# Moving the element output of the ScalarE row-sum activations from SBUF to spare PSUM columns

A Trainium2 kernel in raw Bass, reviewed for correctness before it was run.

## The reference

~~~python
import numpy as np
import jax
import jax.numpy as jnp
def _softmax(x, axis=-1):
    return jax.nn.softmax(x, axis=axis)
def _gelu(x):
    return jax.nn.gelu(x, approximate=True)
def _silu(x):
    return jax.nn.silu(x)
def _sigmoid(x):
    return jax.nn.sigmoid(x)
def _layernorm(x, axis=-1, eps=1e-05):
    m = jnp.mean(x, axis=axis, keepdims=True)
    v = jnp.var(x, axis=axis, keepdims=True)
    return (x - m) / jnp.sqrt(v + eps)
def _scatter_add(tgt, idx, src, axis=0):
    return tgt.at[idx].add(src)
def _segment_sum(src, seg, n):
    return jax.ops.segment_sum(src, seg, n)
kernel_name = 'mk_dlrm_tower_d1_rec_r8_7e560a'
def setup_inputs(seed: int=0):
    np.random.seed(seed)
    _w = jnp.asarray
    def _rec_inputs():
        import jax
        import jax.numpy as jnp
        _tk = jax.random.key(seed)
        dense_ctx = jax.random.normal(jax.random.fold_in(_tk, 190), (512, 16), jnp.float32)
        ids = jnp.stack([jax.random.randint(jax.random.fold_in(_tk, 200 + f), (512,), 0, v, jnp.int32) for f, v in enumerate([1250, 12500, 125000, 12500, 1000, 1250, 1000, 1000, 1250, 12500, 12500, 1250, 12500, 125000, 1000, 125000, 1000, 12500, 1000, 12500, 1000, 12500, 1250, 1250, 1000, 1250, 1000, 1250, 1000, 1250, 1000, 1000])], axis=1)
        tbl_0 = 0.05 * jax.random.normal(jax.random.fold_in(_tk, 500 + 0), (1250, 64), jnp.float32)
        tbl_1 = 0.05 * jax.random.normal(jax.random.fold_in(_tk, 500 + 1), (12500, 64), jnp.float32)
        tbl_2 = 0.05 * jax.random.normal(jax.random.fold_in(_tk, 500 + 2), (125000, 64), jnp.float32)
        tbl_3 = 0.05 * jax.random.normal(jax.random.fold_in(_tk, 500 + 3), (12500, 64), jnp.float32)
        tbl_4 = 0.05 * jax.random.normal(jax.random.fold_in(_tk, 500 + 4), (1000, 64), jnp.float32)
        tbl_5 = 0.05 * jax.random.normal(jax.random.fold_in(_tk, 500 + 5), (1250, 64), jnp.float32)
        tbl_6 = 0.05 * jax.random.normal(jax.random.fold_in(_tk, 500 + 6), (1000, 64), jnp.float32)
        tbl_7 = 0.05 * jax.random.normal(jax.random.fold_in(_tk, 500 + 7), (1000, 64), jnp.float32)
        tbl_8 = 0.05 * jax.random.normal(jax.random.fold_in(_tk, 500 + 8), (1250, 64), jnp.float32)
        tbl_9 = 0.05 * jax.random.normal(jax.random.fold_in(_tk, 500 + 9), (12500, 64), jnp.float32)
        tbl_10 = 0.05 * jax.random.normal(jax.random.fold_in(_tk, 500 + 10), (12500, 64), jnp.float32)
        tbl_11 = 0.05 * jax.random.normal(jax.random.fold_in(_tk, 500 + 11), (1250, 64), jnp.float32)
        tbl_12 = 0.05 * jax.random.normal(jax.random.fold_in(_tk, 500 + 12), (12500, 64), jnp.float32)
        tbl_13 = 0.05 * jax.random.normal(jax.random.fold_in(_tk, 500 + 13), (125000, 64), jnp.float32)
        tbl_14 = 0.05 * jax.random.normal(jax.random.fold_in(_tk, 500 + 14), (1000, 64), jnp.float32)
        tbl_15 = 0.05 * jax.random.normal(jax.random.fold_in(_tk, 500 + 15), (125000, 64), jnp.float32)
        tbl_16 = 0.05 * jax.random.normal(jax.random.fold_in(_tk, 500 + 16), (1000, 64), jnp.float32)
        tbl_17 = 0.05 * jax.random.normal(jax.random.fold_in(_tk, 500 + 17), (12500, 64), jnp.float32)
        tbl_18 = 0.05 * jax.random.normal(jax.random.fold_in(_tk, 500 + 18), (1000, 64), jnp.float32)
        tbl_19 = 0.05 * jax.random.normal(jax.random.fold_in(_tk, 500 + 19), (12500, 64), jnp.float32)
        tbl_20 = 0.05 * jax.random.normal(jax.random.fold_in(_tk, 500 + 20), (1000, 64), jnp.float32)
        tbl_21 = 0.05 * jax.random.normal(jax.random.fold_in(_tk, 500 + 21), (12500, 64), jnp.float32)
        tbl_22 = 0.05 * jax.random.normal(jax.random.fold_in(_tk, 500 + 22), (1250, 64), jnp.float32)
        tbl_23 = 0.05 * jax.random.normal(jax.random.fold_in(_tk, 500 + 23), (1250, 64), jnp.float32)
        tbl_24 = 0.05 * jax.random.normal(jax.random.fold_in(_tk, 500 + 24), (1000, 64), jnp.float32)
        tbl_25 = 0.05 * jax.random.normal(jax.random.fold_in(_tk, 500 + 25), (1250, 64), jnp.float32)
        tbl_26 = 0.05 * jax.random.normal(jax.random.fold_in(_tk, 500 + 26), (1000, 64), jnp.float32)
        tbl_27 = 0.05 * jax.random.normal(jax.random.fold_in(_tk, 500 + 27), (1250, 64), jnp.float32)
        tbl_28 = 0.05 * jax.random.normal(jax.random.fold_in(_tk, 500 + 28), (1000, 64), jnp.float32)
        tbl_29 = 0.05 * jax.random.normal(jax.random.fold_in(_tk, 500 + 29), (1250, 64), jnp.float32)
        tbl_30 = 0.05 * jax.random.normal(jax.random.fold_in(_tk, 500 + 30), (1000, 64), jnp.float32)
        tbl_31 = 0.05 * jax.random.normal(jax.random.fold_in(_tk, 500 + 31), (1000, 64), jnp.float32)
        _rk = jax.random.fold_in(_tk, 7)
        W_top1 = 0.0441942 * jax.random.normal(jax.random.fold_in(_tk, 801), (512, 512), jnp.float32)
        W_top2 = 0.0441942 * jax.random.normal(jax.random.fold_in(_tk, 802), (512, 256), jnp.float32)
        W_top3 = 0.0625 * jax.random.normal(jax.random.fold_in(_tk, 803), (256, 1), jnp.float32)
        b_top1 = jnp.zeros((512,), jnp.float32)
        b_top2 = jnp.zeros((256,), jnp.float32)
        return (dense_ctx, ids, tbl_0, tbl_1, tbl_2, tbl_3, tbl_4, tbl_5, tbl_6, tbl_7, tbl_8, tbl_9, tbl_10, tbl_11, tbl_12, tbl_13, tbl_14, tbl_15, tbl_16, tbl_17, tbl_18, tbl_19, tbl_20, tbl_21, tbl_22, tbl_23, tbl_24, tbl_25, tbl_26, tbl_27, tbl_28, tbl_29, tbl_30, tbl_31, W_top1, b_top1, W_top2, b_top2, W_top3)
    dense_ctx, ids, tbl_0, tbl_1, tbl_2, tbl_3, tbl_4, tbl_5, tbl_6, tbl_7, tbl_8, tbl_9, tbl_10, tbl_11, tbl_12, tbl_13, tbl_14, tbl_15, tbl_16, tbl_17, tbl_18, tbl_19, tbl_20, tbl_21, tbl_22, tbl_23, tbl_24, tbl_25, tbl_26, tbl_27, tbl_28, tbl_29, tbl_30, tbl_31, W_top1, b_top1, W_top2, b_top2, W_top3 = _rec_inputs()
    def _L0_rec_setup():
        import jax, jax.numpy as jnp
        import numpy as np
        key = jax.random.key(seed)
        k1, k2 = jax.random.split(key)
        B, F, D = (512, 32, 64)
        P = F * (F - 1) // 2
        x = jax.random.normal(k1, (B, F, D), dtype=jnp.float32)
        W = jax.random.normal(k2, (P, D, D), dtype=jnp.float32) * (1.0 / np.sqrt(D))
        return {'x': x, 'W': W}
    _L0_rec_all = _L0_rec_setup()
    _L0_rec_in = {k: v for k, v in _L0_rec_all.items() if k in ('W',)}
    del _L0_rec_all
    return {'dense_ctx': dense_ctx, 'ids': ids, 'tbl_0': tbl_0, 'tbl_1': tbl_1, 'tbl_2': tbl_2, 'tbl_3': tbl_3, 'tbl_4': tbl_4, 'tbl_5': tbl_5, 'tbl_6': tbl_6, 'tbl_7': tbl_7, 'tbl_8': tbl_8, 'tbl_9': tbl_9, 'tbl_10': tbl_10, 'tbl_11': tbl_11, 'tbl_12': tbl_12, 'tbl_13': tbl_13, 'tbl_14': tbl_14, 'tbl_15': tbl_15, 'tbl_16': tbl_16, 'tbl_17': tbl_17, 'tbl_18': tbl_18, 'tbl_19': tbl_19, 'tbl_20': tbl_20, 'tbl_21': tbl_21, 'tbl_22': tbl_22, 'tbl_23': tbl_23, 'tbl_24': tbl_24, 'tbl_25': tbl_25, 'tbl_26': tbl_26, 'tbl_27': tbl_27, 'tbl_28': tbl_28, 'tbl_29': tbl_29, 'tbl_30': tbl_30, 'tbl_31': tbl_31, 'W_top1': W_top1, 'b_top1': b_top1, 'W_top2': W_top2, 'b_top2': b_top2, 'W_top3': W_top3, 'L0_rec_W': _L0_rec_in['W']}
def reference(dense_ctx, ids, tbl_0, tbl_1, tbl_2, tbl_3, tbl_4, tbl_5, tbl_6, tbl_7, tbl_8, tbl_9, tbl_10, tbl_11, tbl_12, tbl_13, tbl_14, tbl_15, tbl_16, tbl_17, tbl_18, tbl_19, tbl_20, tbl_21, tbl_22, tbl_23, tbl_24, tbl_25, tbl_26, tbl_27, tbl_28, tbl_29, tbl_30, tbl_31, W_top1, b_top1, W_top2, b_top2, W_top3, L0_rec_W):
    import jax
    import jax.numpy as jnp
    def _L0_rec_ref(x, W):
        import jax, jax.numpy as jnp
        import numpy as np
        F = x.shape[1]
        idx_i, idx_j = np.triu_indices(F, k=1)
        xi = x[:, idx_i, :]
        xj = x[:, idx_j, :]
        left = jnp.einsum('bpd,pde->bpe', xi, W)
        out = jnp.sum(left * xj, axis=-1)
        return out
    e = jnp.stack([tbl_0[ids[:, 0]], tbl_1[ids[:, 1]], tbl_2[ids[:, 2]], tbl_3[ids[:, 3]], tbl_4[ids[:, 4]], tbl_5[ids[:, 5]], tbl_6[ids[:, 6]], tbl_7[ids[:, 7]], tbl_8[ids[:, 8]], tbl_9[ids[:, 9]], tbl_10[ids[:, 10]], tbl_11[ids[:, 11]], tbl_12[ids[:, 12]], tbl_13[ids[:, 13]], tbl_14[ids[:, 14]], tbl_15[ids[:, 15]], tbl_16[ids[:, 16]], tbl_17[ids[:, 17]], tbl_18[ids[:, 18]], tbl_19[ids[:, 19]], tbl_20[ids[:, 20]], tbl_21[ids[:, 21]], tbl_22[ids[:, 22]], tbl_23[ids[:, 23]], tbl_24[ids[:, 24]], tbl_25[ids[:, 25]], tbl_26[ids[:, 26]], tbl_27[ids[:, 27]], tbl_28[ids[:, 28]], tbl_29[ids[:, 29]], tbl_30[ids[:, 30]], tbl_31[ids[:, 31]]], axis=1)
    z = _L0_rec_ref(e, L0_rec_W)
    z = z.reshape(z.shape[0], -1)
    h = jnp.concatenate([z, dense_ctx], axis=1)
    h = jnp.maximum(h @ W_top1 + b_top1, 0.0)
    h = jnp.maximum(h @ W_top2 + b_top2, 0.0)
    y = h @ W_top3
    return y
_drawn_inputs = setup_inputs
def setup_inputs(seed=0):
    import zlib
    import numpy as np
    out = dict(_drawn_inputs(seed))
    spreads = {'b_top1': (0.0, 0.1), 'b_top2': (0.0, 0.1)}
    factors = {}
    for name, (base, spread) in spreads.items():
        noise = np.random.default_rng([zlib.crc32(name.encode()), seed]).standard_normal(out[name].shape)
        drawn = base * np.exp(spread * noise) if base else spread * noise
        out[name] = jnp.asarray(drawn.astype(out[name].dtype))
    for name, factor in factors.items():
        out[name] = (out[name] * factor).astype(out[name].dtype)
    return out
~~~

## The kernel before

This version passed the check below.

~~~python
from contextlib import ExitStack
import numpy as np
import concourse.bass as bass
from concourse import mybir
ALU = mybir.AluOpType
ACT = mybir.ActivationFunctionType
AXIS = mybir.AxisListType
F32 = mybir.dt.float32
I32 = mybir.dt.int32
U32 = mybir.dt.uint32
B, F, D = 512, 32, 64
P = 128
H1, H2 = 512, 256
BT = B // P
NP = F // 2
BANK = 512
GU = 4
PARTS = BT
PB = P
HOT_FIELDS = [4, 6, 7, 14, 16, 18, 20, 24]
FIELDS = [f for f in range(F) if f not in HOT_FIELDS] + HOT_FIELDS
HOT_FROM = NP - len(HOT_FIELDS) // 2
HOT_ROWS, HOT_PER = 1000, 8
HOT_P = HOT_ROWS // HOT_PER
def units(n, *ms):
    return [(n, m) for m in ms]
GROUPS = [
    units(1, 0, None) + units(2, 0, 1),
    units(3, 0, 1, 2, None),
    units(14, 0, 1, 2, 3),
    units(15, 0, 1, 2, 3),
    units(4, 0, 1, 2, 3),
    units(5, 0, 1, 2, 3),
    units(5, 4, None) + units(6, 4, 5),
    units(6, 0, 1, 2, 3),
    units(7, 4, 5, 6, None),
    units(7, 0, 1, 2, 3),
    units(14, 4, 5, 6, 7),
    units(15, 4, 5, 6, 7),
    units(8, 0, 1, 2, 3),
    units(8, 4, 5, 6, 7),
    units(9, 0, 1, 2, 3),
    units(9, 4, 5, 6, 7),
    units(10, 0, 1, 2, 3),
    units(9, 8, None) + units(10, 8, 9),
    units(10, 4, 5, 6, 7),
    units(11, 8, 9, 10, None),
    units(11, 0, 1, 2, 3),
    units(11, 4, 5, 6, 7),
    units(14, 8, 9, 10, 11),
    units(15, 8, 9, 10, 11),
    units(12, 0, 1, 2, 3),
    units(12, 4, 5, 6, 7),
    units(12, 8, 9, 10, 11),
    units(13, 0, 1, 2, 3),
    units(13, 4, 5, 6, 7),
    units(13, 8, 9, 10, 11),
    units(13, 12, None) + units(14, 12, 13),
    units(15, 12, 13, 14, None),
]
NG = len(GROUPS)
ORDER = [
    "t1 h14 h15 h12 2A h13 t4 3A 31C 30C 24A t5 4A t0 28A t6 t3 t8 t7 t2 7C 0C t9 13D t10 12A 10C 6C 18C 5A 8C r4 "
    "s0.13 t11 27C 22A 21A 11C 16C 14C r4 23A 17C 25C 1C 29A 20C r4 26A 19C +t12-15 9A 15D +t4-7 s0.15",
    "11C 31C 8C r4 4A t0-3 2A 3A 6C 28A r1 f0 22A t8-11 7C 26A z0 15C 27C 14C r4 5A 23A 17C 20C 30C 0C r4 12A 10C "
    "24A 19C 25C 16C r4 9A 13C +t0-3 1C +t12-15 21A 18D 29A +t4-7 s1.18",
    "10C 30C r4 28A 3A 31C 25C r2 f1 z1 5A t8-11 23A 2A 27D a0.0 22A 14C 7C 19C 9A 16C r4 s2.27 13P 21A 18C a0.2 "
    "24A 15D 26A 1C 11C 20C r4 s2.15 0C 12A 17C 8C 6C r4 4A +t12-15 29A +t8-11",
    "23A t4-7 21A 19C 10P a0.1 t0-3 29A 15P 31C 1C 17C r4 26A 14P 2A 20P a0.3 4A 3A 27P 9A f2 5A 7D 13D s3.7 z2 "
    "b0 11P 12A a1.0 28A a1.1 22A c0 24A 30C a1.3 0C a1.2 18P 25P 8C 16D s3.13 b1 6C r4 s3.16 c1",
    "r4 f3 z3 a2.0 a2.1 a2.2 a2.3 b2 c2",
]
def steps():
    out = []
    for part, line in enumerate(ORDER):
        for word in line.split():
            at = part + word.count("+")
            kind, rest = word.lstrip("+")[0], word.lstrip("+")[1:]
            if kind == "h":
                out.append(("hot", at, int(rest)))
            elif kind == "t":
                ends = [int(n) for n in rest.split("-")]
                out.append(("turn", at, ends[0], ends[-1] - ends[0] + 1))
            elif kind == "r":
                out.append(("reduce", int(rest)))
            elif kind == "s":
                out.append(("sum",) + tuple(int(n) for n in rest.split(".")))
            elif kind == "f":
                out.append(("fold", int(rest)))
            elif kind == "z":
                out.append(("z", int(rest)))
            elif kind == "a":
                out.append(("l1",) + tuple(int(k) for k in rest.split(".")))
            elif kind in "bc":
                out.append((f"l{2 + (kind == 'c')}", int(rest)))
            else:
                out.append(("main", at, int(word[:-1]), word[-1]))
    return out
STEPS = steps()
WAY = {step[1:3]: step[3] for step in STEPS if step[0] == "main"}
SEQ = [step[:3] if step[0] == "main" else step for step in STEPS if step[0] not in ("reduce", "sum", "fold", "z")]
SLOT = {item: i for i, item in enumerate(SEQ)}
TURN_OF = {(item[1], item[2] + i): item for item in SEQ if item[0] == "turn" for i in range(item[3])}
TURN_OF.update({item[1:]: item for item in SEQ if item[0] == "hot"})
MAINS = [item[1:] for item in SEQ if item[0] == "main"]
GOES = {way: [at for at in MAINS if WAY[at] == way] for way in "CADP"}
HALVED = [at for at in MAINS if WAY[at] in "PQ"]
DVE_SUMS = [step[1:] for step in STEPS if step[0] == "sum"]
COLS_TO = [sum(p <= part for p, _ in GOES["C"]) for part in range(PARTS)]
NACT = len(GOES["A"]) // PARTS
ACT_GROUPS = [g for part, g in GOES["A"] if part == 0]
W_ORDER = [g for part, g in MAINS if part == 0]
GATHERS = [[0, 1, 2, 3, 4, 5, 6, 7, 8, 9, 10, 11], [2, 12, 7, 13, 15, 14, 3, 6, 5, 4, 10, 1, 0, 8, 11, 9], [6, 2, 4, 3, 15,
           1, 12, 13, 0, 14, 7, 5, 10, 8, 11, 9], [10, 2, 9, 4, 0, 15, 6, 13, 12, 14, 11, 8, 5, 7, 3, 1]]
INSIDE = [g for g in range(NG) if any(m is None for _, m in GROUPS[g])]
FIRST = ACT_GROUPS + [g for g in range(NG) if g not in ACT_GROUPS + INSIDE][:16 - NACT]
SECOND = [g for g in range(NG) if g not in FIRST]
PLACE = {g: (c, q) for c, gs in enumerate([FIRST, SECOND]) for q, g in enumerate(gs)}
NZ = 4
def z_place(g, half, i, o):
    c, q = PLACE[g]
    return 32 * (2 * (i % 2) + half) + 2 * q + o, 2 * c + i // 2
FOLDED = [[k for k in range(NZ) if any(WAY[part, g] != "C" and PLACE[g][0] == k // 2 for g in range(NG))]
          for part in range(PARTS)]
LEFT_BUFS = 3
COL_BUFS = 8
ACT_BUFS = 6
DVE_BUFS = 2
POOL_BUFS = 2
ROW_BUFS = 2
SPANS = [slice(0, 2 * PB), slice(2 * PB, 3 * PB), slice(3 * PB, 4 * PB)]
def moving_of(unit, half):
    n, m = unit
    if m is None:
        return n - 1 + half
    return n
def moved(n, m):
    return [n - 1, n] if m is None else [n]
def pair_index(i, j):
    return i * F - i * (i + 1) // 2 + (j - i - 1)
def runs(group):
    out = []
    for i, (n, m) in enumerate(group):
        if m is not None and out and out[-1][3] == n and out[-1][2] is not None:
            out[-1][1] += 1
        else:
            out.append([i, 1, m, n])
    return out
def build(nc, a):
    ctx = ExitStack()
    with ctx:
        def sb(name, shape, dt=F32):
            return ctx.enter_context(nc.sbuf_tensor(name, shape, dt))
        def sem(name):
            return ctx.enter_context(nc.semaphore(name))
        ident = sb("ident", [P, P])
        selector = sb("selector", [P, 62])
        ids = sb("ids", [P, BT, F], I32)
        rows = sb("rows", [P, ROW_BUFS, NP, 2, D])
        xt = sb("xt", [P, 2, NP, PB])
        w = sb("w", [P, NG, GU, P])
        prod_col = sb("prod_col", [P, COL_BUFS, 2, GU, PB])
        prod_act = sb("prod_act", [P, ACT_BUFS, 16, D])
        prod_dve = sb("prod_dve", [P, DVE_BUFS, 16, D])
        dense = sb("dense", [P, 2, B])
        sums = sb("sums", [P, 2, NZ * P])
        prod_pool = sb("prod_pool", [P, POOL_BUFS, 16, D])
        z = sb("z", [P, NZ, B])
        w1 = sb("w1", [P, NZ, H1])
        w2 = sb("w2", [P, H1 // P, H2])
        w3 = sb("w3", [P, H2 // P])
        b1 = sb("b1", [P, H1 // P])
        b2 = sb("b2", [P, H2 // P])
        h1 = sb("h1", [P, H1 // P, 2 * PB])
        h2 = sb("h2", [P, H2 // P, 2 * PB])
        y = sb("y", [1, B])
        row_no = sb("row_no", [HOT_P, HOT_PER], I32)
        row_cast = sb("row_cast", [HOT_P, HOT_PER])
        hot_ids = sb("hot_ids", [P, len(HOT_FIELDS)], I32)
        hot_cast = sb("hot_cast", [P, len(HOT_FIELDS)])
        hot = prod_col[:HOT_P].rearrange("p c h u b -> p (c h u b)").rearrange("p (f k b) -> p f k b", k=HOT_PER, b=PB)
        hot_tables = [t[:HOT_P, i, :].rearrange("p (k d) -> p k d", d=D) for t in (z, w1) for i in range(NZ)]
        left = ctx.enter_context(nc.psum_tensor("left", [P, LEFT_BUFS, 2 * BANK], F32))
        zsum = ctx.enter_context(nc.psum_tensor("zsum", [P, BANK], F32))
        acc = ctx.enter_context(nc.psum_tensor("acc", [P, BANK], F32))
        ids_loaded = sem("ids_loaded")
        hot_ids_loaded = sem("hot_ids_loaded")
        tables_loaded = [sem(f"tables_loaded{n}") for n in range(HOT_FROM, NP)]
        row_no_ready = sem("row_no_ready")
        hot_casts = sem("hot_casts")
        ids_spread = sem("ids_spread")
        hot_made = sem("hot_made")
        rows_loaded = [[sem(f"rows_loaded{s}_{n}") for n in range(NP)] for s in range(ROW_BUFS)]
        w_loaded = [sem(f"w_loaded{c}") for c in range(NG)]
        dense_zero = sem("dense_zero")
        dense_loaded = sem("dense_loaded")
        mlp_loaded = sem("mlp_loaded")
        ident_zero = sem("ident_zero")
        ident_ready = sem("ident_ready")
        selector_zero = sem("selector_zero")
        selector_ready = sem("selector_ready")
        left_done = sem("left_done")
        left_taken = sem("left_taken")
        reduce_done = sem("reduce_done")
        act_added = sem("act_added")
        act_summed = sem("act_summed")
        dve_summed = sem("dve_summed")
        pool_halved = sem("pool_halved")
        pool_summed = sem("pool_summed")
        sums_zero = sem("sums_zero")
        folded = sem("folded")
        z_done = sem("z_done")
        y_stored = sem("y_stored")
        def cols(part):
            return slice(PB * part, PB * part + PB)
        def slot(item):
            return left[:, SLOT[item] % LEFT_BUFS, :]
        def spread(i):
            return (zsum, acc)[i // 4][:HOT_P, PB * (i % 4):PB * (i % 4) + PB]
        def sums_of(part, g):
            c, q = PLACE[g]
            a = sums[:, part % 2, 2 * P * c:2 * P * c + 2 * P]
            return a.rearrange("p (u h r) -> p h u r", u=GU, h=2)[:, :, :, 2 * q:2 * q + 2]
        def gathers(part, n):
            return sum(p % ROW_BUFS == part % ROW_BUFS for p in range(part + 1)) - (
                n >= HOT_FROM and part % ROW_BUFS == 0)
        def count(order, part):
            return sum(p <= part for p, _ in order)
        def summed(part, g):
            way = WAY[part, g]
            if way == "A":
                return act_added, GOES["A"].index((part, g)) + 1
            if way == "P":
                return pool_summed, GOES["P"].index((part, g)) + 1
            return dve_summed, DVE_SUMS.index((part, g)) + 1
        block = ctx.enter_context(nc.Block())
        @block.sync
        def _(sp):
            sp.dma_start(hot_ids[:], a["hot_ids"]).then_inc(hot_ids_loaded, 16)
            sp.dma_start(ids[:], a["ids"].rearrange("(t p) f -> p t f", p=P)).then_inc(ids_loaded, 16)
            for i, f in enumerate(HOT_FIELDS):
                sp.dma_start(hot_tables[i], a[f"tbl_{f}"].rearrange("(p k) d -> p k d", k=HOT_PER)
                             ).then_inc(tables_loaded[i // 2], 16)
            for k, g in enumerate(W_ORDER):
                if k >= 10:
                    sp.wait_ge(rows_loaded[0][GATHERS[0][min((k - 10) // 2 + 1, HOT_FROM - 1)]], 32)
                sp.dma_start(w[:, g, :, :], a["pair_w"][g]).then_inc(w_loaded[g], 16)
            sp.wait_ge(dense_zero, 1)
            for r, u in a["dense_rows"]:
                k = a["dense_rows"].index((r, u))
                sp.dma_start(dense[r:r + 1, u, :], a["dense_t"][k:k + 1, :]).then_inc(dense_loaded, 16)
            sp.wait_ge(left_taken, max(SLOT[item] for item in SEQ if item[0] == "hot") + 1)
            for dst, name in ((w1, "w_top1"), (w2, "w_top2"), (w3, "w_top3"), (b1, "b_top1"), (b2, "b_top2")):
                sp.dma_start(dst[:], a[name]).then_inc(mlp_loaded, 16)
            for i, span in enumerate(SPANS):
                sp.wait_ge(left_taken, SLOT["l3", i] + 1)
                sp.dma_start(a["out"][span, :].rearrange("b o -> o b"), y[:, span]).then_inc(y_stored, 16)
            sp.wait_ge(y_stored, 16 * len(SPANS))
        @block.gpsimd
        def _(pool):
            pool.memset(ident[:], 0.0).then_inc(ident_zero, 1)
            pool.wait_ge(ident_zero, 1)
            pool.affine_select(out=ident[:], in_=ident[:], compare_op=ALU.not_equal, fill=1.0, base=0,
                               pattern=[[-1, P]], channel_multiplier=1).then_inc(ident_ready, 1)
            pool.iota(row_no[:], pattern=[[1, HOT_PER]], base=0, channel_multiplier=HOT_PER).then_inc(row_no_ready, 1)
            pool.wait_ge(ids_loaded, 16)
            for part in range(PARTS):
                if part >= ROW_BUFS:
                    pool.wait_ge(left_taken, max(SLOT["main", part - ROW_BUFS, g] for g in range(NG)) + 1)
                for n in GATHERS[part]:
                    for h in range(2):
                        f = FIELDS[2 * n + h]
                        pool.indirect_dma_start(
                            out=rows[:, part % ROW_BUFS, n, h, :], out_offset=None,
                            in_=a[f"tbl_{f}"],
                            in_offset=bass.IndirectOffsetOnAxis(ap=ids[:, part, f:f + 1].bitcast(U32), axis=0),
                        ).then_inc(rows_loaded[part % ROW_BUFS][n], 16)
            if HALVED:
                pool.wait_ge(sums_zero, 1)
            halved = 0
            for i, (part, g) in enumerate(HALVED):
                pool.wait_ge(left_taken, SLOT["main", part, g] + 1)
                prod = prod_pool[:, i % POOL_BUFS, :, :]
                width = D // 2
                while width > (1 if WAY[part, g] == "P" else D // 8):
                    pool.tensor_tensor(prod[:, :, :width], prod[:, :, :width], prod[:, :, width:2 * width], ALU.add
                                       ).then_inc(pool_halved, 1)
                    halved += 1
                    if width > D // 4 or WAY[part, g] == "P":
                        pool.wait_ge(pool_halved, halved)
                    width //= 2
                if WAY[part, g] == "P":
                    if part >= 2:
                        pool.wait_ge(folded, part - 1)
                    last = prod.rearrange("p (h u o) d -> p h u o d", h=2, o=2)
                    pool.tensor_tensor(sums_of(part, g), last[:, :, :, :, 0], last[:, :, :, :, 1], ALU.add
                                       ).then_inc(pool_summed, 1)
        @block.scalar
        def _(act):
            act.wait_ge(sums_zero, 1)
            act.wait_ge(hot_made, len(HOT_FIELDS))
            for part in range(PARTS):
                if part:
                    act.wait_ge(act_summed, part)
                for j, g in enumerate(g for p, g in GOES["A"] if p == part):
                    act.wait_ge(left_taken, SLOT["main", part, g] + 1)
                    for e in range(16):
                        half, i, o = e // 8, e // 2 % 4, e % 2
                        k = 64 * i + 32 * half + 2 * PLACE[g][1] + o
                        p = prod_act[:, (NACT * part + j) % ACT_BUFS, e, :]
                        op = act.activation(p, p, ACT.Copy, accum_out=acc[:, k:k + 1])
                    op.then_inc(act_added, 1)
                if part >= 2:
                    act.wait_ge(folded, part - 1)
                act.wait_ge(act_added, NACT * (part + 1))
                act.activation(sums[:, part % 2, :2 * P].rearrange("p (k r) -> p k r", r=32)[:, :, :2 * NACT],
                               acc[:, :2 * P].rearrange("p (k r) -> p k r", r=32)[:, :, :2 * NACT],
                               ACT.Copy).then_inc(act_summed, 1)
        @block.vector
        def _(dve):
            dve.memset(selector[:], 0.0).then_inc(selector_zero, 1)
            dve.wait_ge(selector_zero, 1)
            dve.memset(selector[0:D, 30:31], 1.0)
            dve.memset(selector[D:P, 31:32], 1.0).then_inc(selector_ready, 1)
            dve.memset(dense[:], 0.0).then_inc(dense_zero, 1)
            dve.memset(sums[:], 0.0).then_inc(sums_zero, 1)
            dve.wait_ge(row_no_ready, 1)
            dve.tensor_copy(row_cast[:], row_no[:]).then_inc(hot_casts, 1)
            dve.wait_ge(hot_ids_loaded, 16)
            dve.tensor_copy(hot_cast[:], hot_ids[:]).then_inc(hot_casts, 1)
            for i in range(len(HOT_FIELDS)):
                if i == 0:
                    dve.wait_ge(hot_casts, 2)
                if i % 4 == 0:
                    dve.wait_ge(ids_spread, min(i + 4, len(HOT_FIELDS)))
                dve.tensor_tensor(hot[:, i, :, :], spread(i).unsqueeze(1).to_broadcast([HOT_P, HOT_PER, PB]),
                                  row_cast[:].unsqueeze(2).to_broadcast([HOT_P, HOT_PER, PB]), ALU.is_equal
                                  ).then_inc(hot_made, 1)
            def take_hot(item):
                _, part, n = item
                dve.tensor_copy(xt[:, part, n, :], slot(item)[:, :PB]).then_inc(left_taken, 1)
            def take_turned(item):
                _, part, n, count = item
                dve.tensor_copy(xt[:, part % 2, n:n + count, :].rearrange("p n b -> p (n b)"), slot(item)[:, :PB * count]
                                ).then_inc(left_taken, 1)
            def take_row_group(item):
                _, part, g = item
                n, m = GROUPS[g][0]
                way = WAY[part, g]
                ring, bufs, order = {"A": (prod_act, ACT_BUFS, GOES["A"]), "D": (prod_dve, DVE_BUFS, GOES["D"]),
                                     "P": (prod_pool, POOL_BUFS, HALVED), "Q": (prod_pool, POOL_BUFS, HALVED)}[way]
                i = order.index((part, g))
                if i >= bufs:
                    dve.wait_ge(*summed(*order[i - bufs]))
                out = ring[:, i % bufs, :, :]
                for k in range(m, m + GU):
                    if SLOT[TURN_OF[part, k]] > SLOT[item]:
                        dve.wait_ge(rows_loaded[part % ROW_BUFS][k], 32 * gathers(part, k))
                other = rows[:, part % ROW_BUFS, m:m + GU, :, :].rearrange("p m h d -> p (m h d)")
                dve.tensor_tensor(out.rearrange("p (h j) d -> p h (j d)", h=2),
                                  slot(item).rearrange("p (h j) -> p h j", h=2),
                                  other.unsqueeze(1).to_broadcast([P, 2, BANK]), ALU.mult).then_inc(left_taken, 1)
            def take_col_group(item):
                _, part, g = item
                c = GOES["C"].index((part, g))
                if c >= COL_BUFS:
                    dve.wait_ge(reduce_done, c - COL_BUFS + 1)
                turned = max(SLOT[TURN_OF[part, k]] for n, m in GROUPS[g] for k in moved(n, m))
                others = max([SLOT[TURN_OF[part, m]] for n, m in GROUPS[g] if m is not None])
                if others > turned:
                    dve.wait_ge(left_taken, others + 1)
                out = prod_col[:, c % COL_BUFS, :, :, :]
                inp = slot(item).rearrange("p (h u b) -> p h u b", h=2, b=PB)
                for i, count, m, n in runs(GROUPS[g]):
                    if m is None:
                        op = dve.tensor_tensor(out[:, :, i, :], inp[:, :, i, :], xt[:, part % 2, n - 1:n + 1, :],
                                               ALU.mult)
                    else:
                        other = xt[:, part % 2, m:m + count, :].unsqueeze(1).to_broadcast([P, 2, count, PB])
                        op = dve.tensor_tensor(out[:, :, i:i + count, :], inp[:, :, i:i + count, :], other, ALU.mult)
                op.then_inc(left_taken, 1)
            def take_l1(item):
                _, i, k = item
                n = SPANS[i].stop - SPANS[i].start
                dve.tensor_scalar(h1[:, k, :n], slot(item)[:, :n], b1[:, k:k + 1], 0.0, ALU.add, ALU.max
                                  ).then_inc(left_taken, 1)
            def take_l2(item):
                _, i = item
                n = SPANS[i].stop - SPANS[i].start
                for k in range(H2 // P):
                    op = dve.tensor_scalar(h2[:, k, :n], slot(item)[:, BANK * k:BANK * k + n], b2[:, k:k + 1], 0.0,
                                           ALU.add, ALU.max)
                op.then_inc(left_taken, 1)
            def take_l3(item):
                _, i = item
                n = SPANS[i].stop - SPANS[i].start
                dve.tensor_copy(y[:, SPANS[i]], slot(item)[0:1, :n]).then_inc(left_taken, 1)
            def sum_rows(part, g):
                if DVE_SUMS[0] == (part, g):
                    dve.wait_ge(sums_zero, 1)
                if part >= 2:
                    dve.wait_ge(folded, part - 1)
                if WAY[part, g] == "D":
                    dve.wait_ge(left_taken, SLOT["main", part, g] + 1)
                    prod = prod_dve[:, GOES["D"].index((part, g)) % DVE_BUFS, :, :]
                else:
                    i = HALVED.index((part, g))
                    dve.wait_ge(pool_halved, sum(2 if WAY[at] == "Q" else 5 for at in HALVED[:i + 1]))
                    prod = prod_pool[:, i % POOL_BUFS, :, :D // 4]
                dve.tensor_reduce(sums_of(part, g), prod.rearrange("p (h u o) d -> p h u o d", h=2, o=2), AXIS.X, ALU.add
                                  ).then_inc(dve_summed, 1)
            def take_z(part):
                if part == 0:
                    dve.wait_ge(dense_loaded, 16 * NP)
                dve.wait_ge(folded, part + 1)
                dve.tensor_copy(z[:, :2, cols(part)], zsum[:, :2 * PB].rearrange("p (c b) -> p c b", b=PB))
                dve.tensor_tensor(z[:, 2:, cols(part)], zsum[:, 2 * PB:].rearrange("p (c b) -> p c b", b=PB),
                                  dense[:, :, cols(part)], ALU.add).then_inc(z_done, 1)
            for step in STEPS:
                kind = step[0]
                if kind in ("reduce", "fold"):
                    continue
                if kind == "sum":
                    sum_rows(*step[1:])
                    continue
                if kind == "z":
                    take_z(step[1])
                    continue
                item = step[:3] if kind == "main" else step
                if item == ("l1", 0, 0):
                    dve.wait_ge(mlp_loaded, 80)
                dve.wait_ge(left_done, SLOT[item] + 1)
                if kind == "hot":
                    take_hot(item)
                elif kind == "turn":
                    take_turned(item)
                elif kind == "l1":
                    take_l1(item)
                elif kind == "l2":
                    take_l2(item)
                elif kind == "l3":
                    take_l3(item)
                elif step[3] == "C":
                    take_col_group(item)
                else:
                    take_row_group(item)
        @block.tensor
        def _(pe):
            def spread_ids():
                pe.wait_ge(ident_ready, 1)
                pe.wait_ge(hot_casts, 2)
                for i in range(len(HOT_FIELDS)):
                    pe.matmul(spread(i), hot_cast[:, i:i + 1].to_broadcast([P, HOT_P]), ident[:], start=True, stop=True
                              ).then_inc(ids_spread, 1)
            def look_up(item):
                _, part, n = item
                i = 2 * (n - HOT_FROM)
                pe.wait_ge(tables_loaded[n - HOT_FROM], 32)
                pe.wait_ge(hot_made, i + 2)
                for k in range(HOT_PER):
                    for h in range(2):
                        mm = pe.matmul(slot(item)[D * h:D * h + D, :PB], hot_tables[i + h][:, k, :], hot[:, i + h, k, :],
                                       start=(k == 0), stop=(k == HOT_PER - 1), tile_position=(0, D * h))
                mm.then_inc(left_done, 1)
            def turn(item):
                _, part, n, count = item
                for i in range(count):
                    pe.wait_ge(rows_loaded[part % ROW_BUFS][n + i], 32 * gathers(part, n + i))
                    mm = pe.transpose(slot(item)[:, PB * i:PB * i + PB],
                                      rows[:, part % ROW_BUFS, n + i, :, :].rearrange("p h d -> p (h d)"), ident[:])
                mm.then_inc(left_done, 1)
            def row_group(item):
                _, part, g = item
                n = GROUPS[g][0][0]
                for half in range(2):
                    own = slice(D * half, D * half + D)
                    mm = pe.matmul(slot(item)[:, BANK * half:BANK * half + BANK], xt[own, part % 2, n, :],
                                   w[own, g, :, :], start=True, stop=True)
                mm.then_inc(left_done, 1)
            def col_group(item):
                _, part, g = item
                for i, unit in enumerate(GROUPS[g]):
                    for half in range(2):
                        own = slice(D * half, D * half + D)
                        col = BANK * half + PB * i
                        mm = pe.matmul(slot(item)[:, col:col + PB], w[own, g, i, :],
                                       xt[own, part % 2, moving_of(unit, half), :], start=True, stop=True)
                mm.then_inc(left_done, 1)
            def reduce(c):
                part, g = GOES["C"][c]
                pair, q = PLACE[g]
                pe.wait_ge(left_taken, SLOT["main", part, g] + 1)
                first = part == 0 and c == 0 or part > 0 and c == COLS_TO[part - 1]
                if first and part:
                    pe.wait_ge(z_done, part)
                for half in range(2):
                    for odd in range(2):
                        s = 2 * odd + half
                        mm = pe.matmul(zsum[32 * s:32 * s + 32, 2 * PB * pair:2 * PB * pair + 2 * PB],
                                       selector[:, 30 - 2 * q:62 - 2 * q],
                                       prod_col[:, c % COL_BUFS, half, odd::2, :],
                                       start=first, stop=False, tile_position=(0, 32 * s))
                mm.then_inc(reduce_done, 1)
            def fold(part):
                pe.wait_ge(act_summed, part + 1)
                if count(DVE_SUMS, part):
                    pe.wait_ge(dve_summed, count(DVE_SUMS, part))
                if count(GOES["P"], part):
                    pe.wait_ge(pool_summed, count(GOES["P"], part))
                for k in FOLDED[part]:
                    mm = pe.matmul(zsum[:, PB * k:PB * k + PB], sums[:, part % 2, P * k:P * k + P], ident[:],
                                   start=False, stop=(k == FOLDED[part][-1]))
                mm.then_inc(folded, 1)
            def layer1(item):
                _, i, k = item
                pe.wait_ge(mlp_loaded, 80)
                pe.wait_ge(z_done, SPANS[i].stop // PB)
                n = SPANS[i].stop - SPANS[i].start
                for c in range(NZ):
                    mm = pe.matmul(slot(item)[:, :n], w1[:, c, P * k:P * k + P], z[:, c, SPANS[i]],
                                   start=(c == 0), stop=(c == NZ - 1))
                mm.then_inc(left_done, 1)
            def layer2(item):
                _, i = item
                n = SPANS[i].stop - SPANS[i].start
                for o in range(H2 // P):
                    for k in range(H1 // P):
                        if o == 0:
                            pe.wait_ge(left_taken, SLOT["l1", i, k] + 1)
                        mm = pe.matmul(slot(item)[:, BANK * o:BANK * o + n], w2[:, k, P * o:P * o + P], h1[:, k, :n],
                                       start=(k == 0), stop=(k == H1 // P - 1))
                mm.then_inc(left_done, 1)
            def layer3(item):
                _, i = item
                n = SPANS[i].stop - SPANS[i].start
                pe.wait_ge(left_taken, SLOT["l2", i] + 1)
                for k in range(H2 // P):
                    mm = pe.matmul(slot(item)[0:1, :n], w3[:, k:k + 1], h2[:, k, :n],
                                   start=(k == 0), stop=(k == H2 // P - 1))
                mm.then_inc(left_done, 1)
            spread_ids()
            reduced = 0
            for step in STEPS:
                kind = step[0]
                if kind in ("sum", "z"):
                    continue
                if kind == "reduce":
                    for _ in range(step[1]):
                        reduce(reduced)
                        reduced += 1
                    continue
                if kind == "fold":
                    fold(step[1])
                    continue
                item = step[:3] if kind == "main" else step
                if SLOT[item] >= LEFT_BUFS:
                    pe.wait_ge(left_taken, SLOT[item] - LEFT_BUFS + 1)
                if kind == "hot":
                    look_up(item)
                elif kind == "turn":
                    turn(item)
                elif kind == "l1":
                    layer1(item)
                elif kind == "l2":
                    layer2(item)
                elif kind == "l3":
                    layer3(item)
                else:
                    _, part, g, way = step
                    pe.wait_ge(left_taken, max(SLOT[TURN_OF[part, k]] for n, m in GROUPS[g] for k in moved(n, m)) + 1)
                    if part == 0:
                        pe.wait_ge(w_loaded[g], 16)
                    if (part, g) == GOES["C"][0]:
                        pe.wait_ge(selector_ready, 1)
                    if way == "C":
                        col_group(item)
                    else:
                        row_group(item)
def kernel(**inputs):
    import concourse.bacc as bacc
    from concourse.bass_utils import run_bass_kernel_spmd
    w = np.asarray(inputs["L0_rec_W"])
    none = np.zeros((D, D), w.dtype)
    w_top1 = np.asarray(inputs["W_top1"])
    pair_w = np.zeros((NG, P, GU, P), w.dtype)
    row_of = np.zeros((P, NZ), np.int64)
    dense_at = {}
    for g, group in enumerate(GROUPS):
        for i, (n, m) in enumerate(group):
            for half in range(2):
                if m is None:
                    k = n - 1 + half
                    own, others = FIELDS[2 * k + half], [None, None]
                    others[1 - half] = FIELDS[2 * k + 1 - half]
                    place = [len(w) + k] * 2
                else:
                    own, others = FIELDS[2 * n + half], FIELDS[2 * m:2 * m + 2]
                    place = [None, None]
                both = [none, none]
                for o, other in enumerate(others):
                    if other is not None:
                        place[o] = pair_index(min(own, other), max(own, other))
                        both[o] = w[place[o]] if own < other else w[place[o]].T
                pair_w[g, D * half:D * half + D, i] = np.concatenate(both, axis=1)
                for o in range(2):
                    r, c = z_place(g, half, i, o)
                    row_of[r, c] = place[o]
                    if place[o] >= len(w):
                        dense_at[place[o] - len(w)] = (r, c - 2)
    arrays = {f"tbl_{f}": np.asarray(inputs[f"tbl_{f}"]) for f in range(F)}
    arrays["ids"] = np.asarray(inputs["ids"])
    arrays["hot_ids"] = arrays["ids"][:PB, HOT_FIELDS]
    arrays["pair_w"] = pair_w
    arrays["dense_t"] = np.asarray(inputs["dense_ctx"]).T
    arrays["w_top1"] = w_top1[row_of]
    arrays["w_top2"] = np.asarray(inputs["W_top2"]).reshape(H1 // P, P, H2).transpose(1, 0, 2)
    arrays["w_top3"] = np.asarray(inputs["W_top3"]).reshape(H2 // P, P).T
    arrays["b_top1"] = np.asarray(inputs["b_top1"]).reshape(H1 // P, P).T
    arrays["b_top2"] = np.asarray(inputs["b_top2"]).reshape(H2 // P, P).T
    arrays = {k: np.ascontiguousarray(v) for k, v in arrays.items()}
    nc = bacc.Bacc("TRN2", target_bir_lowering=False, num_devices=1)
    aps = {k: nc.dram_tensor(f"{k}_dram", v.shape, mybir.dt.from_np(v.dtype), kind="ExternalInput").ap()
           for k, v in arrays.items()}
    aps["out"] = nc.dram_tensor("out_dram", (B, 1), F32, kind="ExternalOutput").ap()
    aps["dense_rows"] = [dense_at[k] for k in range(NP)]
    build(nc, aps)
    arrays = {f"{k}_dram": v for k, v in arrays.items()}
    return run_bass_kernel_spmd(nc, [arrays], core_ids=[0]).results[0]["out_dram"]
~~~

## The change

ScalarE sums each 64-wide product row with a Copy activation and an accumulator output; the element output itself is not needed. Until now that output was written back over the product in `prod_act`. The new version sends it to the unused upper half of the `acc` bank, rotating over four 64-column pieces, because ScalarE writes PSUM with less latency than SBUF. The row sums, their columns in `acc` and the later copy into `sums` stay as they were.

~~~diff
--- before.py
+++ after.py
@@ -296,8 +296,9 @@
                     pool.tensor_tensor(sums_of(part, g), last[:, :, :, :, 0], last[:, :, :, :, 1], ALU.add
                                        ).then_inc(pool_summed, 1)
         @block.scalar
         def _(act):
+            spill = acc[:, 2 * P:].rearrange("p (e d) -> p e d", d=D)
             act.wait_ge(sums_zero, 1)
             act.wait_ge(hot_made, len(HOT_FIELDS))
             for part in range(PARTS):
                 if part:
@@ -307,9 +308,9 @@
                     for e in range(16):
                         half, i, o = e // 8, e // 2 % 4, e % 2
                         k = 64 * i + 32 * half + 2 * PLACE[g][1] + o
                         p = prod_act[:, (NACT * part + j) % ACT_BUFS, e, :]
-                        op = act.activation(p, p, ACT.Copy, accum_out=acc[:, k:k + 1])
+                        op = act.activation(spill[:, e % 4, :], p, ACT.Copy, accum_out=acc[:, k:k + 1])
                     op.then_inc(act_added, 1)
                 if part >= 2:
                     act.wait_ge(folded, part - 1)
                 act.wait_ge(act_added, NACT * (part + 1))
~~~

## The check

The check is the build for the chip, then a run in the instruction-level simulator with its race detector on. The run must end, and the outputs must be finite and agree with the reference within bounds. The ways it can end:

A. it passes
B. a data race: two accesses to the same memory (SBUF, PSUM or DRAM) that nothing orders, a PSUM bank conflict among them
C. a semaphore race: a wait that different increments can meet, or an increment or clear that is not ordered with a wait and can change what the wait sees
D. deadlock or hang: instructions wait on each other for ever, whether the build finds the cycle, the simulator stops, or the run times out
E. NaN or inf turns up in an output or on the way
F. wrong values: finite, but they differ from the reference by more than the check allows
G. a read of memory that was never written or still holds another tile's data, or an access out of bounds
H. the build refuses the kernel: no space, an operand or instruction that the hardware rules do not allow, or a check of the builder such as low-precision accumulation
I. the chip stops the program with an error

## The review, before the run

The change touches one view, `spill`, and the output operand of the accumulating activation. Semaphores and counts are unchanged.

**Shapes and space.** `acc` is [128, 512] fp32, one bank. `acc[:, 2 * P:]` is columns 256 to 511, and `d=D` splits it into four pieces of 64, so `spill[:, e % 4, :]` is [128, 64], the same shape as `p`. `left` takes six banks, and `zsum` and `acc` one each, so no new space is needed. ScalarE may write fp32 to PSUM, and `accum_out` already did.

**Overlap with the sums.** There are 13 A groups per part, so `PLACE[g][1]` is at most 12. The largest accumulator column is 64·3 + 32 + 2·12 + 1 = 249, below 256. The later copy reads only `acc[:, :2 * P]`. Spill data cannot reach a sum and nothing reads it, so wrong values and NaN are unlikely.

**Other engines on the `acc` bank.** At the start PE writes `spread(4)` to `spread(7)` there, and `spread(6)` and `spread(7)` cover exactly the spill columns. DVE reads them after `ids_spread` and increments `hot_made`. ScalarE starts after `act.wait_ge(hot_made, len(HOT_FIELDS))`, so all eight reads are done and the PE writes before them are ordered too. Afterwards only ScalarE uses the bank, so there is no cross-engine bank conflict.

**`prod_act` ring.** ScalarE now only reads `p`. DVE refills a slot after waiting on `act_added` of the group six back. The increment is on the sixteenth activation and covers the earlier reads. This is safe.

**Accumulator columns.** Within a part each column is written once. Across parts `act.wait_ge(act_summed, part)` separates the copy's read from the next write. This is unchanged.

**Spill pieces.** This is the place to trust least. In one group, e = 0, 4, 8 and 12 all write `spill[:, 0, :]`, and the other pieces go the same way. Across 52 groups there are 832 activations, 208 writes per piece.

No wait stands between e = 0 and e = 4; the `for e in range(16)` loop has none, and only the last activation increments `act_added`. Between groups the only wait is on `left_taken`, a DVE count. It orders ScalarE's own earlier writes only indirectly, through the six-deep ring, so consecutive groups are not ordered either. The wait on `act_added` comes only at the end of the part.

Before the change each activation wrote its own row of `prod_act` and its own column of `acc`, so no two unordered ScalarE instructions wrote the same bytes.

Whether this counts as a race depends on the checker's view of one engine's queue. The passing code guards same-engine hazards outside TensorE consistently:
- `selector` is zeroed, then `dve.wait_ge(selector_zero, 1)` precedes DVE's own overwrite. That is a pure write-after-write.
- The first `sum_rows` waits for `sums_zero` before writing what DVE itself zeroed.
- ScalarE waits on its own `act_summed` before reusing `acc` columns.
- `prod_dve` reuse waits on DVE's own `dve_summed`.

The Trainium skill's "ScalarE: Activation LUTs" says that back-to-back ACTIVATEs overlap by about 93 ns, so queue order alone does not finish one before the next starts. A distance of four probably makes the overwrite harmless in time, and the data is dead. A detector that works from semaphore order sees neither fact: it sees two writes to one address with no edge between them. The first such pair is e = 0 and e = 4 of the first A group.

The case for passing is that the detector may accept writes by one in-order engine as ordered. No line of the old kernel outside TensorE relies on that.

**Deadlock and semaphore races.** No wait or increment was added or moved, so neither arises here.

Chances: A 31%, B 61%, C 1%, D 1%, E 1%, F 1%, G 1%, H 2%, I 1%.

Forecast: B.

## The result

The version failed with a data race.

~~~text
RaceCondition: Single-core race (core 0)
WRITE(acc) without proper synchronization with prior op WRITE(acc) which is Activation instruction #1, but this WRITE is only synchronized with Activation instructions through #0.
Prior Instruction I-640 : ACT Activation wait:S[left_taken]>=5 out=[dt.float32@acc_set+256:[[512, 128], [1, 64]], dt.float32@acc_set:[[512, 128], [1, 1]]] in=[dt.float32@prod_act_set:[[6144, 128], [1, 64]], 0, 1, 0] func=ActivationFunctionType.Copy 
Current Instruction I-644 : ACT Activation out=[dt.float32@acc_set+256:[[512, 128], [1, 64]], dt.float32@acc_set+128:[[512, 128], [1, 1]]] in=[dt.float32@prod_act_set+256:[[6144, 128], [1, 64]], 0, 1, 0] func=ActivationFunctionType.Copy 
~~~

## The repair

A later version passed the same check. Against the failing version:

~~~diff
--- before.py
+++ after.py
@@ -202,7 +202,7 @@
         left_done = sem("left_done")
         left_taken = sem("left_taken")
         reduce_done = sem("reduce_done")
-        act_added = sem("act_added")
+        act_made = sem("act_made")
         act_summed = sem("act_summed")
         dve_summed = sem("dve_summed")
         pool_halved = sem("pool_halved")
@@ -229,7 +229,7 @@
         def summed(part, g):
             way = WAY[part, g]
             if way == "A":
-                return act_added, GOES["A"].index((part, g)) + 1
+                return act_made, 16 * GOES["A"].index((part, g)) + 16
             if way == "P":
                 return pool_summed, GOES["P"].index((part, g)) + 1
             return dve_summed, DVE_SUMS.index((part, g)) + 1
@@ -297,9 +297,9 @@
                                        ).then_inc(pool_summed, 1)
         @block.scalar
         def _(act):
-            spill = acc[:, 2 * P:].rearrange("p (e d) -> p e d", d=D)
             act.wait_ge(sums_zero, 1)
             act.wait_ge(hot_made, len(HOT_FIELDS))
+            made = 0
             for part in range(PARTS):
                 if part:
                     act.wait_ge(act_summed, part)
@@ -309,11 +309,14 @@
                         half, i, o = e // 8, e // 2 % 4, e % 2
                         k = 64 * i + 32 * half + 2 * PLACE[g][1] + o
                         p = prod_act[:, (NACT * part + j) % ACT_BUFS, e, :]
-                        op = act.activation(spill[:, e % 4, :], p, ACT.Copy, accum_out=acc[:, k:k + 1])
-                    op.then_inc(act_added, 1)
+                        spill = acc[:, 2 * P + 64 * (made % 4):2 * P + 64 * (made % 4) + 64]
+                        if made >= 4:
+                            act.wait_ge(act_made, made - 3)
+                        op = act.activation(spill, p, ACT.Copy, accum_out=acc[:, k:k + 1]).then_inc(act_made, 1)
+                        made += 1
                 if part >= 2:
                     act.wait_ge(folded, part - 1)
-                act.wait_ge(act_added, NACT * (part + 1))
+                act.wait_ge(act_made, made)
                 act.activation(sums[:, part % 2, :2 * P].rearrange("p (k r) -> p k r", r=32)[:, :, :2 * NACT],
                                acc[:, :2 * P].rearrange("p (k r) -> p k r", r=32)[:, :, :2 * NACT],
                                ACT.Copy).then_inc(act_summed, 1)
~~~

## Why

The fault lies in these two lines of the failing version together:

`spill = acc[:, 2 * P:].rearrange("p (e d) -> p e d", d=D)`

`op = act.activation(spill[:, e % 4, :], p, ACT.Copy, accum_out=acc[:, k:k + 1])`

Columns 256 to 511 of `acc` give four pieces of 64 columns, and a group has sixteen activations. With `e % 4` the activations e = 0, 4, 8 and 12 all write columns 256 to 319. No wait stands inside `for e in range(16)`, and only the sixteenth activation increments `act_added`. The overwrite of a piece therefore has no semaphore edge to the write before it.

The message can be counted out against the code. The first A item in `ORDER` is `2A`, after `t1 h14 h15 h12`. Its `SLOT` is 4, and `act.wait_ge(left_taken, SLOT["main", part, g] + 1)` becomes the `wait:S[left_taken]>=5` printed with I-640. Group 2 is first in `ACT_GROUPS`, so `PLACE[2]` is (0, 0).

- For e = 0, k is 0, the input is at `prod_act_set` offset 0 and the output is at `acc_set+256`. That is I-640.
- For e = 4, half is 0 and i is 2, so k is 128. The input is at offset 4·64 = 256 and the output is again at `acc_set+256`. That is I-644, which carries no wait.

The accumulator columns, 0 and 128, do not meet. The clash is in the discarded element output alone. The earlier version wrote that output back onto `p`, a different row of `prod_act` for each e, so the same loop had no overlapping writes within a group.

The repair removes the fault with these lines:

- `.then_inc(act_made, 1)` on every activation makes each one's completion visible.
- `if made >= 4:` and `act.wait_ge(act_made, made - 3)` put the missing edge before each reuse. Activation number `made`, counted from 0, needs the first `made - 3` to be complete, and the last of those, number `made - 4`, wrote the same piece.
- `made` runs on across groups and parts. This matters because the second A group, `3A`, would reuse pieces of the first with only a `left_taken` wait. DVE waits for an earlier A group only once `i >= bufs`, that is, from the seventh group.

This is a cure: ScalarE waits for the earlier write to finish. It does not hide the access from the checker.

Other edited lines follow from the new count. `16 * GOES["A"].index((part, g)) + 16` names the same moment as the old group count, and `act.wait_ge(act_made, made)` replaces the old wait at the end of a part. The rename to `act_made` and the new spelling of `spill` cure nothing: 2·P + 64·(`made` % 4) gives the same addresses, since 16 is a multiple of 4.

The evidence does not settle whether the failing version's values were right, because no comparison is shown. Nor does it settle whether the move to PSUM made this kernel faster, or what the added waits cost.

## On a chip

Harm on a chip is unlikely: after the id spread no line reads columns 256 to 511 of `acc`, so the order of the two writes cannot reach the output, and the PSUM page describes collisions between different engines, while here ScalarE alone uses the bank. The skill does show that back-to-back ACTIVATEs overlap, so queue order is no proof that one has finished. No run on a chip is shown.

## The review in hindsight

The review chose B and named the clashing pair: "The first such pair is e = 0 and e = 4 of the first A group." The tool reported exactly those two activations.

The step that decided it was asking what orders ScalarE against itself, after the bank had been cleared of other engines. The review set the sixteen writes against four pieces, found no wait in the loop and saw that only the last activation increments `act_added`. It also saw that `left_taken` does not order consecutive groups.

Its remaining doubt was whether the detector accepts two writes from one in-order queue. It used passing code as evidence: `dve.wait_ge(selector_zero, 1)` before DVE overwrites part of what DVE itself had zeroed. That is the same kind of hazard, write after write on one engine, guarded by a semaphore. The result bears out that reading. The 31% it left on a pass reflected this question alone, and no flaw in the reasoning shows.

## What to carry to other kernels

When a discarded output is moved to a small scratch area, treat the scratch as a ring: count its pieces against the writes between two waits. The race detector here reported two ScalarE writes to the same bytes without a semaphore edge, although nobody reads the data. Check that before each reuse a wait covers the completion of the write one ring length back, and that its count runs on across the outer loops. Check also whether anything reads the scratch or another engine uses its bank, since such accesses need ordering of their own.
